# A change to a kernel

A Trainium2 kernel in raw Bass. Each change is traced through the code before it is run; then its result is given, and at the end why.

## The inputs

From the reference program:

~~~python
kernel_name = 'mk_seq_postln_d1_jaxref_r8_c4c50a'
~~~

The reference program's inputs, by name, type and shape:

~~~text
L0_attn_x: float32 [2, 1024, 256]
L0_attn_w_aq: float32 [4, 4, 256, 128]
L0_attn_w_ak: float32 [4, 256, 128]
L0_attn_w_av: float32 [4, 256, 128]
L0_attn_w_ao: float32 [4, 4, 128, 256]
L0_ffn_gate_w: float32 [256, 64]
L0_ffn_bias: float32 [64]
L0_ffn_w_gate: float32 [64, 256, 96]
L0_ffn_w_up: float32 [64, 256, 96]
L0_ffn_w_down: float32 [64, 96, 256]
L0_ffn_ws_gate: float32 [256, 96]
L0_ffn_ws_up: float32 [256, 96]
L0_ffn_ws_down: float32 [96, 256]
~~~

## The kernel

This version passes the check below. Parts that the changes do not touch are left out, as marked.

~~~python
from contextlib import ExitStack
import numpy as np
import concourse.bass as bass
from concourse import mybir
ALU = mybir.AluOpType
ACT = mybir.ActivationFunctionType
AX_X = mybir.AxisListType.X
F32 = mybir.dt.float32
F32R = mybir.dt.float32r
BF16 = mybir.dt.bfloat16
U32 = mybir.dt.uint32
P = 128
B, T, M = 2, 1024, 256
G, H, D = 4, 4, 128
NT = T // P
TILES = B * NT
MC = M // P
HD = H * D
NEG = -1e30
EPS = 1e-5
E, K, F = 64, 6, 96
EG, KG = 8, 4
SCALE = 2.5
CAP = 2 * (256 * K // E)
PAIRS = E // 2
WB = 8
ROUNDS = PAIRS // WB
EB = 4
FB = 4
HALF = P // 2
TOKENS = B * T
W_AT, S_AT, T_AT, ROW = M, M + K, M + 2 * K, M + 16
FAR = 1.0e5
UNITS = TILES * G
HEADS = UNITS * H
PTB = 3
LAG = 2
SUM_LINKS = 4
EXPERT_LINKS = 6
RING = 3
XB = 3
BLOCKS = ["K", "V", 0, 1, 2, 3]
def blocks(u):
    return u // G % NT + 1
def schedule():
    seq, waiting = [], []
    def product():
        u, j = waiting.pop(0)
        if j == 0:
            seq.append(("linv", u))
        seq.append(("pv", u, j))
        if j == blocks(u) - 1:
            seq.append(("omul", u))
    def lagging(n):
        u, h = divmod(n, H)
        for j in range(-(-h * blocks(u) // H), -(-(h + 1) * blocks(u) // H)):
            seq.append(("ptrans", u, j))
            waiting.append((u, j))
            if len(waiting) > LAG:
                product()
            yield j
    def drain(below):
        while waiting and waiting[0][0] < below:
            product()
    def misc(i, g, h):
        out = {(0, 0): [("qkt", i, 1)], (0, 1): [("proj", i, 2)], (1, 0): [("qkt", i, 2)],
               (1, 1): [("proj", i, 3)], (2, 0): [("qkt", i, 3)]}.get((g, h), [])[:]
        p, n = i - 1, i + 1
        if n < TILES:
            out += {(1, 3): [("xt", n)], (2, 1): [("proj", n, "K")]}.get((g, h), [])
            if n % NT:
                out += {(2, 3): [("qkt", n, "K"), ("proj", n, 0)], (3, 1): [("qkt", n, 0), ("proj", n, 1)],
# ... lines 73 to 82 left out
    for n in range(HEADS):
# ... lines 84 to 96 left out
        before = n - late
        first = True
        if before >= 0 and before // (NT * G * H) == n // (NT * G * H):
            for _ in lagging(before):
                if first:
# ... lines 102 to 111 left out
    drain(UNITS)
    p = TILES - 1
    seq += [("pick", p - 1, 6), ("pick", p - 1, 7), ("count", p - 1), ("place", p - 1)]
    seq += [(s, p) for s in ("outproj", "norm", "x1t", "rtr")] + [("pick", p, 0), ("ht", p), ("pick", p, 1), ("sd", p)]
    seq += [("pick", p, n) for n in range(2, 8)] + [("count", p), ("place", p)]
    return seq
RINGED = ("xt", "proj", "qkt", "ptrans", "linv", "outproj", "x1t", "rtr", "ht", "count", "sd")
def ring_places(seq):
    places, n = {}, 0
    for s in seq:
        if s[0] in RINGED:
            places[s] = (n % RING, n // RING)
            n += 1
    return places, [len(range(r, n, RING)) for r in range(RING)]
SEQ = schedule()
PLACE, TURNS = ring_places(SEQ)
PT_AT = {s[1:]: n for n, s in enumerate(s for s in SEQ if s[0] == "ptrans")}
PT_ALL = len(PT_AT)
PROJ_AT = {s[1:]: n for n, s in enumerate(s for s in SEQ if s[0] == "proj")}
ROPE_AT = {k: n for n, k in enumerate(k for k in PROJ_AT if k[1] != "V")}
QKT_AT = {s[1:]: n for n, s in enumerate(s for s in SEQ if s[0] == "qkt")}
assert [s[1:] for s in SEQ if s[0] == "qkt"] == list(ROPE_AT)
def build(nc, x, w_aq, w_ak, w_av, w_ao, gate_w, bias, w_gate, w_up, w_down, ws_gate, ws_up, ws_down,
          rope_cos, rope_sin, out):
    slot_rows = nc.dram_tensor("slot_rows", (E * HALF, ROW), F32, kind="Internal").ap()
    expert_rows = nc.dram_tensor("expert_rows", (TOKENS * K, M), F32, kind="Internal").ap()
    z_rows = nc.dram_tensor("z_rows", (TOKENS, M), F32, kind="Internal").ap()
    xf = x.rearrange("b t m -> (b t) m")
    of = out.rearrange("b t m -> (b t) m")
    with ExitStack() as ctx:
        def sb(name, shape, dt, where=ctx):
            return where.enter_context(nc.sbuf_tensor(name, shape, dt))
        def sem(name):
            return ctx.enter_context(nc.semaphore(name))
# ... lines 146 to 153 left out
        pool_cell = sb("pool_cell", [P, 1], F32)
        dve_cell = sb("dve_cell", [P, 1], F32)
        held = sb("held", [1, 8], F32)
        bias_sb = sb("bias_sb", [P, E], F32)
        blank = sb("blank", [P, ROW], F32)
        token = sb("token", [P, 1], F32)
        taken = sb("taken", [P, E], BF16)
        wr_hi = sb("wr_hi", [P, MC, 256], F32R)
        wr_lo = sb("wr_lo", [P, MC, 256], F32R)
        wsd_hi = sb("wsd_hi", [F, M], F32R)
        wsd_lo = sb("wsd_lo", [F, M], F32R)
# ... lines 165 to 170 left out
        v_sb = sb("v_sb", [P, NT, G * D], F32, att)
# ... lines 172 to 175 left out
        cos_sb = sb("cos_sb", [P, NT, D // 2], F32, att)
        sin_sb = sb("sin_sb", [P, NT, D // 2], F32, att)
# ... lines 178 to 180 left out
        q_cos = sb("q_cos", [P, H, 2, D // 2], F32, att)
        q_sin = sb("q_sin", [P, H, 2, D // 2], F32, att)
# ... lines 183 to 187 left out
        ot = sb("ot", [P, G, HD], F32, att)
# ... lines 189 to 250 left out
        fout = sb("fout", [P, FB, M], F32, exp)
        exp.close()
        s_ps = ctx.enter_context(nc.psum_tensor("s_ps", [P, 2, T], F32))
        o_ps = ctx.enter_context(nc.psum_tensor("o_ps", [P, 512], F32))
        ring = ctx.enter_context(nc.psum_tensor("ring", [P, RING, 512], F32))
        const_ready = sem("const_ready")
        pool_own = sem("pool_own")
        w_loaded = [sem(f"w_loaded{n}") for n in range(6)]
        wo_loaded = sem("wo_loaded")
        wr_loaded = sem("wr_loaded")
        wsd_loaded = sem("wsd_loaded")
        table_loaded = sem("table_loaded")
        bias_loaded = sem("bias_loaded")
        whi_ready = sem("whi_ready")
        wlo_ready = sem("wlo_ready")
        wlo_pool_ready = sem("wlo_pool_ready")
        wmisc_hi_ready = sem("wmisc_hi_ready")
        wmisc_lo_ready = sem("wmisc_lo_ready")
        picked = sem("picked")
        slot_now_ready = sem("slot_now_ready")
        hid_e_ready = sem("hid_e_ready")
        htr_ready = sem("htr_ready")
# ... lines 273 to 279 left out
        xt_hi_ready = sem("xt_hi_ready")
        proj_ready = sem("proj_ready")
        rot_ready = sem("rot_ready")
        qkt_ready = sem("qkt_ready")
        qk_hi_ready = sem("qk_hi_ready")
        scores_ready = sem("scores_ready")
        max_ready = sem("max_ready")
        probs_ready = sem("probs_ready")
# ... lines 288 to 331 left out
        def score_cols(n):
            few = blocks(n // H) <= 4
            start = 512 * (n // 2 % 2) if few else 0
            return slice(start, start + blocks(n // H) * P)
        def scores_used(n):
            few = blocks(n // H) <= 4 and (n < 2 or blocks((n - 2) // H) <= 4)
            return n - 3 if few else n - 1
        def at(b, per, n):
            return b * per + n
        w_raw = probs[:, :, :, :].rearrange("p s h t -> p (s h t)")[:, 0:6 * H * MC * D].rearrange(
            "p (n x) -> p n x", n=6)
        w_hi_f = w_hi[:, :, :, :, :].rearrange("p n h c d -> p n (h c d)")
        w_lo_f = w_lo[:, :, :, :, :].rearrange("p n h c d -> p n (h c d)")
        raw_r = v_sb[:, 0, :].rearrange("p (c n) -> p c n", c=MC)
        raw_d = v_sb[0:F, 1, 0:M]
        PASSES = ((0, 0), (0, 1), (1, 0))
        def read(eng, step):
            r, turn = PLACE[step]
            eng.wait_ge(ring_read[r], turn + 1)
        def reader(ins, step):
            ins.then_inc(ring_read[PLACE[step][0]], 1)
        def bank(step):
            return ring[:, PLACE[step][0], :]
        def used(eng, semaphore, n):
            if not (isinstance(n, int) and n <= 0):
                eng.wait_ge(semaphore, n)
        @block.sync
        def _(sp):
            def load_x(i):
                sp.dma_start(x_sb[:, i % XB, :], xf[i * P:(i + 1) * P, :]).then_inc(x_loaded[i % XB], 16)
            load_x(0)
            for n, name in enumerate(BLOCKS):
                src = {"K": w_ak, "V": w_av}.get(name)
                src = w_aq[name] if src is None else src
                sp.dma_start(w_raw[:, n, :].rearrange("p (h y) -> p h y", h=H),
                             src.rearrange("h (p c) d -> p h (c d)", c=MC)).then_inc(w_loaded[n], 16)
                if n == 0:
                    sp.dma_start(cos_sb[:, :, :], rope_cos.rearrange("(n p) d -> p n d", p=P)).then_inc(table_loaded, 16)
                    sp.dma_start(sin_sb[:, :, :], rope_sin.rearrange("(n p) d -> p n d", p=P)).then_inc(table_loaded, 16)
            sp.dma_start(raw_r[:, :, 0:E], gate_w.rearrange("(p c) e -> p c e", c=MC)).then_inc(wr_loaded, 16)
            sp.dma_start(raw_r[:, :, E:E + F], ws_gate.rearrange("(p c) e -> p c e", c=MC)).then_inc(wr_loaded, 16)
            sp.dma_start(raw_r[:, :, E + F:], ws_up.rearrange("(p c) e -> p c e", c=MC)).then_inc(wr_loaded, 16)
            sp.dma_start(raw_d, ws_down).then_inc(wsd_loaded, 16)
            load_x(1)
            sp.dma_start(wo[:, :, :], w_ao.rearrange("g h d m -> d (g h) m")).then_inc(wo_loaded, 16)
            sp.dma_start(bias_sb[:, :], bias.rearrange("(a e) -> a e", a=1).to_broadcast([P, E])).then_inc(bias_loaded, 16)
            sp.wait_ge(const_ready, 1)
            sp.dma_start(slot_rows.rearrange("(p n) r -> p n r", p=P),
                         blank[:, :].rearrange("p (a r) -> p a r", a=1).to_broadcast([P, E * HALF // P, ROW])
                         ).then_inc(blank_stored, 16)
            def blank_experts(i):
                sp.dma_start(expert_rows[i * P * K:(i + 1) * P * K, :].rearrange("(p n) m -> p n m", p=P),
                             blank[:, 0:M].rearrange("p (a r) -> p a r", a=1).to_broadcast([P, K, M])
                             ).then_inc(experts_blank, 16)
            for s in SEQ:
                if s[0] == "xt" and 1 <= s[1] < TILES - 1:
                    i = s[1] + 1
                    if i >= XB:
                        sp.wait_ge(var_ready, i - XB + 1)
                    load_x(i)
                if s[0] == "proj" and s[2] == 3:
                    sp.wait_ge(proj_ready, PROJ_AT[s[1:]] + 1)
                    blank_experts(s[1])
                if s[0] == "sd":
# ... lines 396 to 398 left out
            sp.wait_ge(z_stored, 16 * TILES)
            sp.wait_ge(proj_ready, len(PROJ_AT))
            def load_pair(n, k):
                for a, w in enumerate((w_gate, w_up)):
                    sp.dma_start(wgu[:, k, :, a, :, :].rearrange("p e c f -> p e (c f)"),
                                 w[bass.ds(2 * n, 2), :, :].rearrange("e (p c) f -> p e (c f)", c=MC)
                                 ).then_inc(experts_loaded[k], 16)
                sp.dma_start(wdn[:, k, :, :], w_down[bass.ds(2 * n, 2), :, :].rearrange("e f m -> f e m")
                             ).then_inc(experts_loaded[k], 16)
            def load_slots(n, k):
                sp.dma_start(srow[:, k, :], slot_rows[bass.ds(n * P, P), :]).then_inc(srow_loaded[k], 16)
# ... lines 410 to 423 left out
            def sums(t, k):
                used(sp, fvar_ready, t - FB + 1)
                sp.dma_start(yk[:, k, :, :], expert_rows[bass.ds(t * P * K, P * K), :].rearrange(
                    "(p k) m -> p k m", k=K)).then_inc(yk_loaded[k], 16)
                sp.dma_start(zf[:, k, :], z_rows[bass.ds(t * P, P), :]).then_inc(zf_loaded[k], 16)
            def store(t, k):
                sp.wait_ge(fout_ready, t + 1)
                sp.dma_start(of[bass.ds(t * P, P), :], fout[:, k, :]).then_inc(out_stored[k], 16)
# ... lines 432 to 442 left out
        def _(pool):
            own = [0]
            def link(ins):
                own[0] += 1
                ins.then_inc(pool_own, 1)
                pool.wait_ge(pool_own, own[0])
            link(pool.memset(blank[:, :], 0.0))
            pool.memset(blank[:, S_AT:S_AT + K], -1.0).then_inc(const_ready, 1)
            link(pool.memset(ident[:, :], 0.0))
            link(pool.affine_select(out=ident[:, :], in_=ident[:, :], compare_op=ALU.not_equal, fill=1.0, base=0,
                                    pattern=[[-1, P]], channel_multiplier=1))
            link(pool.tensor_copy(ident_bf[:, :], ident[:, :]))
            link(pool.memset(causal_bf[:, :], 0.0))
            link(pool.affine_select(out=causal_bf[:, :], in_=causal_bf[:, :], compare_op=ALU.is_ge, fill=NEG, base=0,
                                    pattern=[[-1, P]], channel_multiplier=1))
            link(pool.memset(before_bf[:, :], 0.0))
            link(pool.affine_select(out=before_bf[:, :], in_=before_bf[:, :], compare_op=ALU.is_ge, fill=1.0, base=0,
                                    pattern=[[-1, P]], channel_multiplier=1))
            link(pool.memset(ones_bf[:, :], 1.0))
            link(pool.memset(minus_half[:, :], -0.5))
            link(pool.memset(taken[:, :], 0.0))
            link(pool.memset(row[:, :, :], 0.0))
            link(pool.iota(iota_e[:, :], pattern=[[1, E]], base=0, channel_multiplier=0,
                           allow_small_or_imprecise_dtypes=True))
            link(pool.iota(choice_far[:, :], pattern=[[1, K]], base=-int(FAR), channel_multiplier=0,
                           allow_small_or_imprecise_dtypes=True))
            pool.iota(token[:, :], pattern=[[0, 1]], base=-P, channel_multiplier=1,
                      allow_small_or_imprecise_dtypes=True).then_inc(const_ready, 1)
            for n in (4, 5):
                pool.wait_ge(whi_ready, n + 1)
                pool.tensor_tensor(w_lo_f[:, n, :], w_raw[:, n, :], w_hi_f[:, n, :].bitcast(F32), ALU.subtract
                                   ).then_inc(wlo_pool_ready, 1)
            def stand(n):
                used(pool, stood, n)
                pool.tensor_tensor(pool_cell[:, 0:1], minus_half[:, :], minus_half[:, :], ALU.mult).then_inc(stood, 1)
            for s in SEQ:
                if s[0] == "proj" and s[2] != "V":
                    n = ROPE_AT[s[1:]]
                    read(pool, s)
                    if n >= 1:
                        pool.wait_ge(qkt_ready, n)
                    pool.tensor_tensor(q_rot[:, :, 0, :], q_cos[:, :, 0, :], q_sin[:, :, 1, :], ALU.subtract)
                    pool.tensor_tensor(q_rot[:, :, 1, :], q_cos[:, :, 1, :], q_sin[:, :, 0, :], ALU.add
                                       ).then_inc(rot_ready, 1)
                if s[0] == "outproj":
                    pool.wait_ge(var_ready, s[1] + 1)
                    pool.tensor_tensor(rstd[:, :], var_eps[:, :], minus_half[:, :], ALU.pow).then_inc(rstd_ready, 1)
                if s[0] == "place":
# ... lines 491 to 494 left out
                    for k in range(K):
                        pool.indirect_dma_start(
                            slot_rows[:, :], bass.IndirectOffsetOnAxis(ap=slot_u[:, i % 2, k:k + 1], axis=0),
                            row[:, i % 2, :], None, bounds_check=E * HALF - 1, oob_is_err=False
                        ).then_inc(scattered[i % 2], 16)
            def send(n, k):
                pool.wait_ge(goal_ready, n + 1)
                pool.wait_ge(erow_ready, n + 1)
                stand(n)
                pool.indirect_dma_start(
                    expert_rows[:, :], bass.IndirectOffsetOnAxis(ap=goal_u[:, k % EB:k % EB + 1], axis=0),
                    erow[:, k % EB, :], None, bounds_check=TOKENS * K - 1, oob_is_err=False
                ).then_inc(erow_sent[k % EB], 16)
# ... lines 508 to 514 left out
            def half(r, k):
                pool.wait_ge(yk_loaded[k], at(r, 16, 16))
                pool.tensor_tensor(yk[:, k, 0:3, :], yk[:, k, 0:3, :], yk[:, k, 3:6, :], ALU.add).then_inc(half_ready, 1)
            def deviation(r, k):
                pool.wait_ge(fvar_ready, at(r, FB, k + 1))
                pool.tensor_tensor(frs[:, k, :], fve[:, k, :], minus_half[:, :], ALU.pow).then_inc(frs_ready, 1)
# ... lines 521 to 524 left out
                        deviation(r, k - 1)
                deviation(r, FB - 1)
        @block.scalar
        def _(act):
            def split(hi, raw):
                return act.activation(hi, raw, ACT.Copy)
            for n in range(6):
                act.wait_ge(w_loaded[n], 16)
                split(w_hi_f[:, n, :], w_raw[:, n, :]).then_inc(whi_ready, 1)
            act.wait_ge(wr_loaded, 48)
            split(wr_hi[:, :, :], raw_r).then_inc(wmisc_hi_ready, 1)
            act.wait_ge(wsd_loaded, 16)
            split(wsd_hi[:, :], raw_d).then_inc(wmisc_hi_ready, 1)
            act.wait_ge(wmisc_lo_ready, 2)
            for s in SEQ:
                kind = s[0]
                if kind == "xt":
                    act.wait_ge(xt_ready, s[1] + 1)
                    if s[1] >= 1:
                        act.wait_ge(proj_ready, 6 * s[1])
                    split(xt_hi[:, :, :], bank(s)[:, 0:MC * P].rearrange("p (c t) -> p c t", c=MC)
                          ).then_inc(xt_hi_ready, 1)
                if kind == "proj" and s[2] == "V":
                    act.wait_ge(proj_ready, PROJ_AT[s[1:]] + 1)
                    if s[1] == NT:
                        act.wait_ge(pv_done, PT_ALL // B)
                    reader(act.activation(v_sb[:, s[1] % NT, :], bank(s), ACT.Copy), s)
                if kind == "qkt":
                    i, name = s[1:]
                    act.wait_ge(qkt_ready, QKT_AT[s[1:]] + 1)
                    if name == "K":
                        if i == NT:
                            act.wait_ge(scores_ready, HEADS // B)
                        c = i % NT * P
                        dst, src = kt_hi[:, :, c:c + P], bank(s).rearrange("p (g t) -> p g t", g=G)
                    else:
                        u = i * G + name
                        dst, src = qt_hi[:, u % 2, :], bank(s)
                        if u >= 2:
                            act.wait_ge(scores_ready, H * (u - 1))
                    split(dst, src).then_inc(qk_hi_ready, 1)
                if kind == "exp":
                    u, h = s[1:]
                    n = u * H + h
                    act.wait_ge(max_ready, n + 1)
                    if u < 2:
                        act.wait_ge(wlo_ready, 4)
                        act.wait_ge(wlo_pool_ready, 2)
                    else:
                        act.wait_ge(ptrans_ready, PT_AT[(u - 2, blocks(u - 2) - 1)] + 1)
                        act.wait_ge(inv_ready, u - 1)
                    act.activation(probs[:, u % 2, h, 0:blocks(u) * P], s_ps[:, n % 2, score_cols(n)], ACT.Exp,
                                   bias=neg_max[:, n % 8:n % 8 + 1],
                                   accum_out=row_sum[:, u % 2, h:h + 1]).then_inc(probs_ready, 1)
                if kind == "ptrans":
                    n = PT_AT[s[1:]]
                    act.wait_ge(ptrans_ready, n + 1)
                    if n >= PTB:
                        act.wait_ge(pv_done, n - PTB + 1)
                    reader(act.activation(pt[:, n % PTB, :], bank(s), ACT.Copy), s)
                if kind == "linv":
                    u = s[1]
                    act.wait_ge(linv_ready, u + 1)
                    if u >= 1:
                        act.wait_ge(o_ready, u)
                    reader(act.activation(inv_row[:, :], bank(s), ACT.Copy), s)
                if kind == "x1t":
                    act.wait_ge(x1t_ready, s[1] + 1)
# ... lines 593 to 601 left out
                if kind == "ht":
                    act.wait_ge(ht_ready, s[1] + 1)
                    if s[1] >= 1:
                        act.wait_ge(sd_ready, s[1])
                    split(ht_hi[:, :], bank(s)[0:F, 0:P]).then_inc(ht_hi_ready, 1)
            act.wait_ge(attention_left, 1)
            def slots_in(n, k):
                act.wait_ge(st_ready, n + 1)
                used(act, gu_ready, n - 1)
                act.activation(sxt[:, k % 2, :, :], s_ps[:, k % 2, 0:MC * P].rearrange("p (c s) -> p c s", c=MC),
                               ACT.Copy).then_inc(sxt_ready, 1)
            def gate_exp(n, k):
                act.wait_ge(gu_ready, n + 1)
                used(act, hid_e_ready, n)
                act.activation(gexp[:, :], s_ps[:, k % 2, 512:512 + F], ACT.Exp, scale=-1.0
                               ).then_inc(gexp_ready, 1)
            def hidden_in(r, k):
                n, k = at(r, WB, k), k % WB
                act.wait_ge(htr_ready, n + 1)
                used(act, dn_ready, n - 1)
                act.activation(hid_t[:, k % 2, :], ring[0:F, 2, 0:P], ACT.Copy).then_inc(hid_t_ready, 1)
            def rows_out(r, k):
                n, r, k = at(r, WB, k), r + k // WB, k % WB
                act.wait_ge(dn_ready, n + 1)
                used(act, erow_sent[k % EB], at(r, 16 * WB // EB, 16 * (k // EB)))
                act.activation(erow[:, k % EB, :], ring[:, k % 2, 0:M], ACT.Copy, scale=slot_w[:, k:k + 1]
                               ).then_inc(erow_ready, 1)
            def expert_round(r, last=False):
                for k in range(WB):
                    n = at(r, WB, k)
                    if not (last and k == WB - 1):
                        slots_in(n + 1, k + 1)
                    gate_exp(n, k)
                    if k >= 2 or not isinstance(r, int) or r > 0:
                        rows_out(r, k - 2)
                    if k >= 1 or not isinstance(r, int) or r > 0:
                        hidden_in(r, k - 1)
# ... lines 639 to 646 left out
            def scale(r, k):
                n = at(r, FB, k)
                act.wait_ge(nmr_ready, n + 1)
                used(act, out_stored[k], at(r, 16, 0))
                act.activation(fout[:, k, :], ysum[:, k, :], ACT.Identity, bias=nmr[:, k, :], scale=frs[:, k, :]
                               ).then_inc(fout_ready, 1)
            for k in range(FB):
# ... lines 654 to 657 left out
        @block.tensor
        def _(pe):
            def begin(step):
                r, turn = PLACE[step]
                if turn >= 1:
                    pe.wait_ge(ring_read[r], turn)
            pe.wait_ge(const_ready, 2)
            for s in SEQ:
                kind = s[0]
                if kind in RINGED:
                    begin(s)
                if kind == "xt":
                    i = s[1]
                    pe.wait_ge(x_loaded[i % XB], 16 * (i // XB + 1))
                    xc = x_sb[:, i % XB, :].rearrange("t (p c) -> t c p", c=MC)
                    for c in range(MC):
                        ins = pe.transpose(bank(s)[:, c * P:(c + 1) * P], xc[:, c, :], ident[:, :])
                    ins.then_inc(xt_ready, 1)
                if kind == "proj":
                    i, name = s[1:]
                    n = BLOCKS.index(name)
                    read(pe, ("xt", i))
                    pe.wait_ge(whi_ready, n + 1)
                    if n < 4:
                        pe.wait_ge(wlo_ready, n + 1)
                    else:
                        pe.wait_ge(wlo_pool_ready, n - 3)
                    for c in range(MC):
                        for xp, wp in PASSES:
                            ins = pe.matmul(bank(s), (xt_hi, xt_lo)[xp][:, c, :], (w_hi, w_lo)[wp][:, n, :, c, :],
                                            start=(c == 0 and xp == wp == 0), stop=(c == MC - 1 and xp == 1))
                    ins.then_inc(proj_ready, 1)
                if kind == "qkt":
                    pe.wait_ge(rot_ready, QKT_AT[s[1:]] + 1)
                    for h in range(H):
                        ins = pe.transpose(bank(s)[:, h * P:(h + 1) * P],
                                           q_rot[:, h, :, :].rearrange("p a d -> p (a d)"), ident[:, :])
                    ins.then_inc(qkt_ready, 1)
                if kind == "score":
                    u, h = s[1:]
                    (i, g), n = divmod(u, G), u * H + h
                    read(pe, ("qkt", i, g))
                    if h == 0:
                        read(pe, ("qkt", i, "K"))
                    heads_done = scores_used(n)
                    if heads_done > 0:
# ... lines 704 to 724 left out
                if kind == "pv":
# ... lines 726 to 732 left out
                    pe.matmul(o_ps[:, :], v_sb[:, j, g * D:(g + 1) * D], pt[:, n % PTB, :],
                              start=(j == 0), stop=(j == blocks(u) - 1)).then_inc(pv_done, 1)
                if kind == "linv":
                    u = s[1]
# ... lines 737 to 756 left out
                if kind == "rtr":
                    read(pe, ("x1t", s[1]))
                    pe.wait_ge(wmisc_lo_ready, 2)
                    for c in range(MC):
                        for xp, wp in PASSES:
# ... lines 762 to 780 left out
            def slots_t(r, k):
                n, r, k = at(r, WB, k), r + k // WB, k % WB
                pe.wait_ge(srow_loaded[k], at(r, 16, 16))
                used(pe, sxt_ready, n - 1)
                xc = srow[:, k, 0:M].rearrange("t (p c) -> t c p", c=MC)
                for c in range(MC):
                    ins = pe.transpose(s_ps[:, k % 2, c * P:(c + 1) * P], xc[:, c, :], ident[:, :])
                ins.then_inc(st_ready, 1)
            def gate_up(r, k):
                n = at(r, WB, k)
                pe.wait_ge(experts_loaded[k], at(r, 48, 48))
                pe.wait_ge(sxt_ready, n + 1)
                used(pe, hid_e_ready, n - 1)
                for e in range(2):
                    half = slice(e * HALF, (e + 1) * HALF)
                    for c in range(MC):
                        ins = pe.matmul(s_ps[half, k % 2, 512:512 + 2 * F], sxt[:, k % 2, c, half],
                                        wgu[:, k, e, :, c, :], start=(c == 0), stop=(c == MC - 1))
                ins.then_inc(gu_ready, 1)
            def hidden_t(r, k):
                n, k = at(r, WB, k), k % WB
                pe.wait_ge(hid_e_ready, n + 1)
                used(pe, hid_t_ready, n)
                pe.transpose(ring[0:F, 2, 0:P], hid_e[:, k % 2, :], ident[:, :]).then_inc(htr_ready, 1)
            def down(r, k):
                n, k = at(r, WB, k), k % WB
                pe.wait_ge(hid_t_ready, n + 1)
                used(pe, erow_ready, n - 1)
                for e in range(2):
                    half = slice(e * HALF, (e + 1) * HALF)
                    ins = pe.matmul(ring[half, k % 2, 0:M], hid_t[:, k % 2, half], wdn[:, k, e, :],
                                    start=True, stop=True)
                ins.then_inc(dn_ready, 1)
            def expert_round(r, last=False):
                for k in range(WB):
                    if not (last and k == WB - 1):
                        slots_t(r, k + 1)
                    gate_up(r, k)
                    if k >= 2 or not isinstance(r, int) or r > 0:
                        down(r, k - 2)
                    if k >= 1 or not isinstance(r, int) or r > 0:
                        hidden_t(r, k - 1)
            slots_t(0, 0)
# ... lines 824 to 828 left out
            hidden_t(ROUNDS - 1, WB - 1)
            down(ROUNDS - 1, WB - 1)
        @block.vector
        def _(dve):
            def low(lo, raw, hi):
                return dve.tensor_tensor(lo, raw, hi.bitcast(F32), ALU.subtract)
            for n in range(4):
                dve.wait_ge(whi_ready, n + 1)
                low(w_lo_f[:, n, :], w_raw[:, n, :], w_hi_f[:, n, :]).then_inc(wlo_ready, 1)
            dve.wait_ge(wmisc_hi_ready, 2)
            low(wr_lo[:, :, :], raw_r, wr_hi[:, :, :]).then_inc(wmisc_lo_ready, 1)
            low(wsd_lo[:, :], raw_d, wsd_hi[:, :]).then_inc(wmisc_lo_ready, 1)
            dve.wait_ge(bias_loaded, 16)
            dve.wait_ge(const_ready, 2)
            dve.wait_ge(table_loaded, 32)
            links = [0]
            def later(ins):
                links[0] += 1
                ins.then_inc(dve_own, 1)
            def settled():
                dve.wait_ge(dve_own, links[0])
            def after(ins):
                later(ins)
                settled()
            def hold(n):
                dve.tensor_copy(held[0:1, n:n + 1], minus_half[0:1, :])
            def wide(ap, n):
                return ap.rearrange("p (a x) -> p a x", a=1).to_broadcast([P, n, ap.shape[1]])
            def each(ap, n):
                return ap.rearrange("p (x a) -> p x a", a=1).to_broadcast([P, ap.shape[1], n])
            for s in SEQ:
                kind = s[0]
                if kind == "xt":
                    dve.wait_ge(xt_hi_ready, s[1] + 1)
                    reader(low(xt_lo[:, :, :], bank(s)[:, 0:MC * P].rearrange("p (c t) -> p c t", c=MC),
                               xt_hi[:, :, :]), s)
                if kind == "proj" and s[2] != "V":
                    i, n = s[1], ROPE_AT[s[1:]]
                    dve.wait_ge(proj_ready, PROJ_AT[s[1:]] + 1)
                    if n >= 1:
                        dve.wait_ge(rot_ready, n)
                    src = bank(s).rearrange("p (x d) -> p x d", d=D // 2)
                    dve.tensor_tensor(q_cos[:, :, :, :].rearrange("p h a d -> p (h a) d"), src,
                                      wide(cos_sb[:, i % NT, :], 2 * H), ALU.mult)
                    reader(dve.tensor_tensor(q_sin[:, :, :, :].rearrange("p h a d -> p (h a) d"), src,
                                             wide(sin_sb[:, i % NT, :], 2 * H), ALU.mult), s)
                if kind == "qkt":
                    i, name = s[1:]
                    dve.wait_ge(qk_hi_ready, QKT_AT[s[1:]] + 1)
                    if name == "K":
                        kt_cols = slice(i % NT * P, (i % NT + 1) * P)
                        reader(low(kt_lo[:, :, kt_cols], bank(s).rearrange("p (g t) -> p g t", g=G),
                                   kt_hi[:, :, kt_cols]), s)
                    else:
                        u = i * G + name
                        reader(low(qt_lo[:, u % 2, :], bank(s), qt_hi[:, u % 2, :]), s)
                if kind == "score":
                    u, h = s[1:]
                    n = u * H + h
                    dve.wait_ge(scores_ready, n + 1)
                    dve.tensor_reduce(neg_max[:, n % 8:n % 8 + 1], s_ps[:, n % 2, score_cols(n)], AX_X, ALU.max,
                                      negate=True).then_inc(max_ready, 1)
                if kind == "ptrans" and s[2] == 0:
                    u = s[1]
                    dve.wait_ge(probs_ready, H * (u + 1))
# ... lines 894 to 896 left out
                if kind == "omul":
                    u = s[1]
                    i, g = divmod(u, G)
                    read(dve, ("linv", u))
                    dve.wait_ge(pv_done, PT_AT[(u, blocks(u) - 1)] + 1)
                    if i >= 1:
                        dve.wait_ge(attn_ready, i)
                    dve.tensor_tensor(ot[:, g, :], o_ps[:, :], inv_row[:, :], ALU.mult).then_inc(o_ready, 1)
                if kind == "outproj":
                    i = s[1]
# ... lines 907 to 912 left out
                if kind == "norm":
# ... lines 914 to 917 left out
                    dve.tensor_scalar(row[:, i % 2, 0:M], y_sb[:, :], mean_var[:, 0:1], rstd[:, 0:1],
                                      ALU.subtract, ALU.mult).then_inc(x1_ready, 1)
                    after(dve.tensor_scalar(token[:, :], token[:, :], float(P), None, ALU.add))
                    dve.tensor_copy(row[:, i % 2, T_AT:T_AT + 1], token[:, :])
                if kind == "x1t":
                    dve.wait_ge(x1t_hi_ready, s[1] + 1)
                    reader(low(x1t_lo[:, :, :], bank(s)[:, 0:MC * P].rearrange("p (c t) -> p c t", c=MC),
                               x1t_hi[:, :, :]), s)
                if kind == "rtr":
# ... lines 927 to 930 left out
                    after(dve.reciprocal(sig[:, :], sig[:, :]))
                    after(dve.tensor_tensor(hid[:, :], bank(s)[:, E:E + F], sig[:, E:], ALU.mult))
                    reader(dve.tensor_tensor(hid[:, :], bank(s)[:, E + F:E + 2 * F], hid[:, :], ALU.mult), s)
                if kind == "pick":
                    i, part = s[1:]
                    settled()
                if kind == "pick" and part == 0:
                    after(dve.tensor_tensor(biased[:, :], sig[:, 0:E], bias_sb[:, :], ALU.add))
                    for n in range(EG - 1):
                        dve.max(top2[:, n, :], biased[:, n * 8:(n + 1) * 8])
                    later(dve.max(top2[:, EG - 1, :], biased[:, E - 8:]))
                if kind == "pick" and part == 1:
                    after(dve.tensor_tensor(group[:, :], top2[:, :, 0], top2[:, :, 1], ALU.add))
                    later(dve.max(group_top[:, :], group[:, :]))
                if kind == "pick" and part == 2:
                    after(dve.max_index(group_at[:, :], group_top[:, :], group[:, :]))
                    later(dve.tensor_copy(group_atf[:, :], group_at[:, :]))
                if kind == "pick" and part == 3:
                    after(dve.tensor_tensor(kept4[:, :, :], each(iota_e[:, 0:EG], KG),
                                            wide(group_atf[:, 0:KG], EG), ALU.is_equal))
                    later(dve.tensor_reduce(kept[:, :], kept4[:, :, :], AX_X, ALU.add))
                if kind == "pick" and part == 4:
                    dve.tensor_tensor(open_[:, :].rearrange("p (g e) -> p g e", g=EG),
                                      biased[:, :].rearrange("p (g e) -> p g e", g=EG),
                                      each(kept[:, :], E // EG), ALU.mult)
                    after(dve.tensor_scalar(barred[:, :], kept[:, :], 1.0, -NEG, ALU.subtract, ALU.mult))
                    later(dve.tensor_tensor(open_[:, :].rearrange("p (g e) -> p g e", g=EG),
                                            open_[:, :].rearrange("p (g e) -> p g e", g=EG),
# ... lines 959 to 991 left out
                if kind == "place":
# ... lines 993 to 999 left out
                    after(dve.scalar_tensor_tensor(row[:, i % 2, S_AT:S_AT + K], top_atf[:, 0:K], float(HALF),
                                                             pos6[:, :], ALU.mult, ALU.add))
                    dve.tensor_copy(slot_u[:, i % 2, :], row[:, i % 2, S_AT:S_AT + K]).then_inc(placed, 1)
            dve.wait_ge(placed, TILES)
            dve.tensor_copy(dve_cell[:, :], pos6[:, 0:1]).then_inc(attention_left, 1)
            dve.wait_ge(slot_now_ready, 1)
            links[0] = 0
            def after2(r, ins):
                links[0] += 1
                ins.then_inc(dve_own2, 1)
                return at(r, EXPERT_LINKS * WB, links[0])
            def need(mark):
                dve.wait_ge(dve_own2, mark)
            def expert_round(r):
                links[0] = 0
                for k in range(WB):
# ... lines 1016 to 1041 left out
                    used(dve, htr_ready, n - 1)
                    dve.tensor_tensor(hid_e[:, k % 2, :], gate_up[:, F:], gsig[:, :], ALU.mult).then_inc(hid_e_ready, 1)
                assert links[0] == EXPERT_LINKS * WB, links[0] / WB
            expert_round(0)
            with dve.Fori(1, ROUNDS) as r:
                expert_round(r)
            def add(r, ins):
                links[0] += 1
                ins.then_inc(fin_own, 1)
                dve.wait_ge(fin_own, at(r, SUM_LINKS * FB, links[0]))
            def add_up(r, k):
                t = at(r, FB, k)
                dve.wait_ge(half_ready, t + 1)
                dve.wait_ge(zf_loaded[k], at(r, 16, 16))
                used(dve, fout_ready, t - FB + 1)
                dve.tensor_tensor(ysum[:, k, :], yk[:, k, 0, :], zf[:, k, :], ALU.add)
                add(r, dve.tensor_tensor(yk[:, k, 1, :], yk[:, k, 1, :], yk[:, k, 2, :], ALU.add))
                add(r, dve.tensor_tensor(ysum[:, k, :], ysum[:, k, :], yk[:, k, 1, :], ALU.add))
                add(r, dve.bn_stats(fstats[:, :], ysum[:, k, :]))
                hold(k)
                add(r, dve.bn_aggr(fmv[:, k, :], fstats[:, :]))
                dve.tensor_scalar(fve[:, k, :], fmv[:, k, 1:2], EPS, None, ALU.add).then_inc(fvar_ready, 1)
            def shift(r, k):
                dve.wait_ge(frs_ready, at(r, FB, k + 1))
                dve.tensor_scalar(nmr[:, k, :], fmv[:, k, 0:1], -1.0, frs[:, k, 0:1], ALU.mult, ALU.mult
                                  ).then_inc(nmr_ready, 1)
            def final_round(r):
                links[0] = 0
                for k in range(FB):
                    add_up(r, k)
                    if k:
                        shift(r, k - 1)
                shift(r, FB - 1)
                assert links[0] == SUM_LINKS * FB, links
# ... lines 1076 to 1078 left out
_INS = ["L0_attn_x", "L0_attn_w_aq", "L0_attn_w_ak", "L0_attn_w_av", "L0_attn_w_ao", "L0_ffn_gate_w", "L0_ffn_bias",
        "L0_ffn_w_gate", "L0_ffn_w_up", "L0_ffn_w_down", "L0_ffn_ws_gate", "L0_ffn_ws_up", "L0_ffn_ws_down"]
def rope_tables():
    half = D // 2
    freqs = np.power(10000.0, -np.arange(half) / half).astype(np.float32)
    angles = (np.arange(T, dtype=np.float32)[:, None] * freqs[None, :]).astype(np.float64)
    scale = float(D) ** -0.25
    return (np.cos(angles) * scale).astype(np.float32), (np.sin(angles) * scale).astype(np.float32)
def kernel(**inputs):
# ... lines 1088 to 1093 left out
    for name, a in [(n, np.ascontiguousarray(inputs[n])) for n in _INS] + [("rope_cos", cos), ("rope_sin", sin)]:
        arrays[f"in_{name}_dram"] = a
        args.append(nc.dram_tensor(f"in_{name}_dram", a.shape, _mybir.dt.from_np(a.dtype), kind="ExternalInput").ap())
    args.append(nc.dram_tensor("out_0_dram", (B, T, M), F32, kind="ExternalOutput").ap())
# ... lines 1098 to 1101 left out
~~~

## The check

Each version is built for the chip and then run in the instruction-level simulator with its race detector on. The run must end, and the outputs must be finite and agree with the reference within bounds. A version can fail by a data race, a semaphore race, a deadlock, NaN or inf, wrong values, a read of memory that it has not written, or a refusal by the build. The simulator fills memory that was never written with NaN and refuses most reads of bytes that still belong to an earlier tile.

## Change 1, to the kernel above

~~~diff
--- before.py
+++ after.py
@@ -39,14 +39,17 @@
 EXPERT_LINKS = 6
 RING = 3
 XB = 3
+POOL_TILES = (3, 4, 5, 6, 7)
 BLOCKS = ["K", "V", 0, 1, 2, 3]
+SPLIT_AT = {("xt", 0): ["K"], ("qkt", 0, "K"): [0], ("qkt", 0, 0): [1, "V"], ("score", 0, 0): [2, 3]}
+BLOCKS_IN_TURN = [n for names in SPLIT_AT.values() for n in names]
 def blocks(u):
     return u // G % NT + 1
 def schedule():
     seq, waiting = [], []
     def product():
         u, j = waiting.pop(0)
-        if j == 0:
+        if j == blocks(u) - 1:
             seq.append(("linv", u))
         seq.append(("pv", u, j))
         if j == blocks(u) - 1:
@@ -115,6 +118,8 @@
     seq += [(s, p) for s in ("outproj", "norm", "x1t", "rtr")] + [("pick", p, 0), ("ht", p), ("pick", p, 1), ("sd", p)]
     seq += [("pick", p, n) for n in range(2, 8)] + [("count", p), ("place", p)]
     return seq
+def by_pool(step):
+    return step[1] % NT in POOL_TILES
 RINGED = ("xt", "proj", "qkt", "ptrans", "linv", "outproj", "x1t", "rtr", "ht", "count", "sd")
 def ring_places(seq):
     places, n = {}, 0
@@ -254,6 +259,7 @@
         o_ps = ctx.enter_context(nc.psum_tensor("o_ps", [P, 512], F32))
         ring = ctx.enter_context(nc.psum_tensor("ring", [P, RING, 512], F32))
         const_ready = sem("const_ready")
+        ident_ready = sem("ident_ready")
         pool_own = sem("pool_own")
         w_loaded = [sem(f"w_loaded{n}") for n in range(6)]
         wo_loaded = sem("wo_loaded")
@@ -261,9 +267,8 @@
         wsd_loaded = sem("wsd_loaded")
         table_loaded = sem("table_loaded")
         bias_loaded = sem("bias_loaded")
-        whi_ready = sem("whi_ready")
-        wlo_ready = sem("wlo_ready")
-        wlo_pool_ready = sem("wlo_pool_ready")
+        whi_ready = [sem(f"whi_ready{n}") for n in range(6)]
+        wlo_ready = [sem(f"wlo_ready{n}") for n in range(6)]
         wmisc_hi_ready = sem("wmisc_hi_ready")
         wmisc_lo_ready = sem("wmisc_lo_ready")
         picked = sem("picked")
@@ -342,8 +347,8 @@
             "p (n x) -> p n x", n=6)
         w_hi_f = w_hi[:, :, :, :, :].rearrange("p n h c d -> p n (h c d)")
         w_lo_f = w_lo[:, :, :, :, :].rearrange("p n h c d -> p n (h c d)")
-        raw_r = v_sb[:, 0, :].rearrange("p (c n) -> p c n", c=MC)
-        raw_d = v_sb[0:F, 1, 0:M]
+        raw_r = ot[:, 0, :].rearrange("p (c n) -> p c n", c=MC)
+        raw_d = ot[0:F, 1, 0:M]
         PASSES = ((0, 0), (0, 1), (1, 0))
         def read(eng, step):
             r, turn = PLACE[step]
@@ -352,6 +357,8 @@
             ins.then_inc(ring_read[PLACE[step][0]], 1)
         def bank(step):
             return ring[:, PLACE[step][0], :]
+        def wide(ap, n):
+            return ap.rearrange("p (a x) -> p a x", a=1).to_broadcast([P, n, ap.shape[1]])
         def used(eng, semaphore, n):
             if not (isinstance(n, int) and n <= 0):
                 eng.wait_ge(semaphore, n)
@@ -360,7 +367,8 @@
             def load_x(i):
                 sp.dma_start(x_sb[:, i % XB, :], xf[i * P:(i + 1) * P, :]).then_inc(x_loaded[i % XB], 16)
             load_x(0)
-            for n, name in enumerate(BLOCKS):
+            for name in BLOCKS_IN_TURN:
+                n = BLOCKS.index(name)
                 src = {"K": w_ak, "V": w_av}.get(name)
                 src = w_aq[name] if src is None else src
                 sp.dma_start(w_raw[:, n, :].rearrange("p (h y) -> p h y", h=H),
@@ -372,9 +380,9 @@
             sp.dma_start(raw_r[:, :, E:E + F], ws_gate.rearrange("(p c) e -> p c e", c=MC)).then_inc(wr_loaded, 16)
             sp.dma_start(raw_r[:, :, E + F:], ws_up.rearrange("(p c) e -> p c e", c=MC)).then_inc(wr_loaded, 16)
             sp.dma_start(raw_d, ws_down).then_inc(wsd_loaded, 16)
+            sp.dma_start(bias_sb[:, :], bias.rearrange("(a e) -> a e", a=1).to_broadcast([P, E])).then_inc(bias_loaded, 16)
             load_x(1)
             sp.dma_start(wo[:, :, :], w_ao.rearrange("g h d m -> d (g h) m")).then_inc(wo_loaded, 16)
-            sp.dma_start(bias_sb[:, :], bias.rearrange("(a e) -> a e", a=1).to_broadcast([P, E])).then_inc(bias_loaded, 16)
             sp.wait_ge(const_ready, 1)
             sp.dma_start(slot_rows.rearrange("(p n) r -> p n r", p=P),
                          blank[:, :].rearrange("p (a r) -> p a r", a=1).to_broadcast([P, E * HALF // P, ROW])
@@ -446,11 +454,12 @@
                 own[0] += 1
                 ins.then_inc(pool_own, 1)
                 pool.wait_ge(pool_own, own[0])
-            link(pool.memset(blank[:, :], 0.0))
-            pool.memset(blank[:, S_AT:S_AT + K], -1.0).then_inc(const_ready, 1)
             link(pool.memset(ident[:, :], 0.0))
             link(pool.affine_select(out=ident[:, :], in_=ident[:, :], compare_op=ALU.not_equal, fill=1.0, base=0,
                                     pattern=[[-1, P]], channel_multiplier=1))
+            pool.memset(pool_cell[:, :], 0.0).then_inc(ident_ready, 1)
+            link(pool.memset(blank[:, :], 0.0))
+            pool.memset(blank[:, S_AT:S_AT + K], -1.0).then_inc(const_ready, 1)
             link(pool.tensor_copy(ident_bf[:, :], ident[:, :]))
             link(pool.memset(causal_bf[:, :], 0.0))
             link(pool.affine_select(out=causal_bf[:, :], in_=causal_bf[:, :], compare_op=ALU.is_ge, fill=NEG, base=0,
@@ -468,10 +477,6 @@
                            allow_small_or_imprecise_dtypes=True))
             pool.iota(token[:, :], pattern=[[0, 1]], base=-P, channel_multiplier=1,
                       allow_small_or_imprecise_dtypes=True).then_inc(const_ready, 1)
-            for n in (4, 5):
-                pool.wait_ge(whi_ready, n + 1)
-                pool.tensor_tensor(w_lo_f[:, n, :], w_raw[:, n, :], w_hi_f[:, n, :].bitcast(F32), ALU.subtract
-                                   ).then_inc(wlo_pool_ready, 1)
             def stand(n):
                 used(pool, stood, n)
                 pool.tensor_tensor(pool_cell[:, 0:1], minus_half[:, :], minus_half[:, :], ALU.mult).then_inc(stood, 1)
@@ -481,6 +486,12 @@
                     read(pool, s)
                     if n >= 1:
                         pool.wait_ge(qkt_ready, n)
+                    if by_pool(s):
+                        i = s[1] % NT
+                        raw = q_cos[:, :, :, :].rearrange("p h a d -> p (h a) d")
+                        link(pool.tensor_tensor(q_sin[:, :, :, :].rearrange("p h a d -> p (h a) d"), raw,
+                                                wide(sin_sb[:, i, :], 2 * H), ALU.mult))
+                        link(pool.tensor_tensor(raw, raw, wide(cos_sb[:, i, :], 2 * H), ALU.mult))
                     pool.tensor_tensor(q_rot[:, :, 0, :], q_cos[:, :, 0, :], q_sin[:, :, 1, :], ALU.subtract)
                     pool.tensor_tensor(q_rot[:, :, 1, :], q_cos[:, :, 1, :], q_sin[:, :, 0, :], ALU.add
                                        ).then_inc(rot_ready, 1)
@@ -528,15 +539,16 @@
         def _(act):
             def split(hi, raw):
                 return act.activation(hi, raw, ACT.Copy)
-            for n in range(6):
-                act.wait_ge(w_loaded[n], 16)
-                split(w_hi_f[:, n, :], w_raw[:, n, :]).then_inc(whi_ready, 1)
-            act.wait_ge(wr_loaded, 48)
-            split(wr_hi[:, :, :], raw_r).then_inc(wmisc_hi_ready, 1)
-            act.wait_ge(wsd_loaded, 16)
-            split(wsd_hi[:, :], raw_d).then_inc(wmisc_hi_ready, 1)
-            act.wait_ge(wmisc_lo_ready, 2)
             for s in SEQ:
+                for name in SPLIT_AT.get(s, []):
+                    n = BLOCKS.index(name)
+                    act.wait_ge(w_loaded[n], 16)
+                    split(w_hi_f[:, n, :], w_raw[:, n, :]).then_inc(whi_ready[n], 1)
+                if s == ("score", 0, 0):
+                    act.wait_ge(wr_loaded, 48)
+                    split(wr_hi[:, :, :], raw_r).then_inc(wmisc_hi_ready, 1)
+                    act.wait_ge(wsd_loaded, 16)
+                    split(wsd_hi[:, :], raw_d).then_inc(wmisc_hi_ready, 1)
                 kind = s[0]
                 if kind == "xt":
                     act.wait_ge(xt_ready, s[1] + 1)
@@ -549,6 +561,12 @@
                     if s[1] == NT:
                         act.wait_ge(pv_done, PT_ALL // B)
                     reader(act.activation(v_sb[:, s[1] % NT, :], bank(s), ACT.Copy), s)
+                if kind == "proj" and s[2] != "V" and by_pool(s):
+                    n = ROPE_AT[s[1:]]
+                    act.wait_ge(proj_ready, PROJ_AT[s[1:]] + 1)
+                    if n >= 1:
+                        act.wait_ge(rot_ready, n)
+                    reader(act.activation(q_cos[:, :, :, :].rearrange("p h a d -> p (h a d)"), bank(s), ACT.Copy), s)
                 if kind == "qkt":
                     i, name = s[1:]
                     act.wait_ge(qkt_ready, QKT_AT[s[1:]] + 1)
@@ -568,8 +586,8 @@
                     n = u * H + h
                     act.wait_ge(max_ready, n + 1)
                     if u < 2:
-                        act.wait_ge(wlo_ready, 4)
-                        act.wait_ge(wlo_pool_ready, 2)
+                        for n in range(6):
+                            act.wait_ge(wlo_ready[n], 1)
                     else:
                         act.wait_ge(ptrans_ready, PT_AT[(u - 2, blocks(u - 2) - 1)] + 1)
                         act.wait_ge(inv_ready, u - 1)
@@ -661,9 +679,11 @@
                 r, turn = PLACE[step]
                 if turn >= 1:
                     pe.wait_ge(ring_read[r], turn)
-            pe.wait_ge(const_ready, 2)
+            pe.wait_ge(ident_ready, 1)
             for s in SEQ:
                 kind = s[0]
+                if s == ("score", 0, 0):
+                    pe.wait_ge(const_ready, 2)
                 if kind in RINGED:
                     begin(s)
                 if kind == "xt":
@@ -677,11 +697,7 @@
                     i, name = s[1:]
                     n = BLOCKS.index(name)
                     read(pe, ("xt", i))
-                    pe.wait_ge(whi_ready, n + 1)
-                    if n < 4:
-                        pe.wait_ge(wlo_ready, n + 1)
-                    else:
-                        pe.wait_ge(wlo_pool_ready, n - 3)
+                    pe.wait_ge(wlo_ready[n], 1)
                     for c in range(MC):
                         for xp, wp in PASSES:
                             ins = pe.matmul(bank(s), (xt_hi, xt_lo)[xp][:, c, :], (w_hi, w_lo)[wp][:, n, :, c, :],
@@ -832,15 +848,6 @@
         def _(dve):
             def low(lo, raw, hi):
                 return dve.tensor_tensor(lo, raw, hi.bitcast(F32), ALU.subtract)
-            for n in range(4):
-                dve.wait_ge(whi_ready, n + 1)
-                low(w_lo_f[:, n, :], w_raw[:, n, :], w_hi_f[:, n, :]).then_inc(wlo_ready, 1)
-            dve.wait_ge(wmisc_hi_ready, 2)
-            low(wr_lo[:, :, :], raw_r, wr_hi[:, :, :]).then_inc(wmisc_lo_ready, 1)
-            low(wsd_lo[:, :], raw_d, wsd_hi[:, :]).then_inc(wmisc_lo_ready, 1)
-            dve.wait_ge(bias_loaded, 16)
-            dve.wait_ge(const_ready, 2)
-            dve.wait_ge(table_loaded, 32)
             links = [0]
             def later(ins):
                 links[0] += 1
@@ -852,21 +859,31 @@
                 settled()
             def hold(n):
                 dve.tensor_copy(held[0:1, n:n + 1], minus_half[0:1, :])
-            def wide(ap, n):
-                return ap.rearrange("p (a x) -> p a x", a=1).to_broadcast([P, n, ap.shape[1]])
             def each(ap, n):
                 return ap.rearrange("p (x a) -> p x a", a=1).to_broadcast([P, ap.shape[1], n])
+            dve.wait_ge(const_ready, 2)
             for s in SEQ:
+                for name in SPLIT_AT.get(s, []):
+                    n = BLOCKS.index(name)
+                    dve.wait_ge(whi_ready[n], 1)
+                    low(w_lo_f[:, n, :], w_raw[:, n, :], w_hi_f[:, n, :]).then_inc(wlo_ready[n], 1)
+                if s == ("score", 0, 0):
+                    dve.wait_ge(wmisc_hi_ready, 2)
+                    low(wr_lo[:, :, :], raw_r, wr_hi[:, :, :]).then_inc(wmisc_lo_ready, 1)
+                    low(wsd_lo[:, :], raw_d, wsd_hi[:, :]).then_inc(wmisc_lo_ready, 1)
+                    dve.wait_ge(wmisc_lo_ready, 2)
                 kind = s[0]
                 if kind == "xt":
                     dve.wait_ge(xt_hi_ready, s[1] + 1)
                     reader(low(xt_lo[:, :, :], bank(s)[:, 0:MC * P].rearrange("p (c t) -> p c t", c=MC),
                                xt_hi[:, :, :]), s)
-                if kind == "proj" and s[2] != "V":
+                if kind == "proj" and s[2] != "V" and not by_pool(s):
                     i, n = s[1], ROPE_AT[s[1:]]
                     dve.wait_ge(proj_ready, PROJ_AT[s[1:]] + 1)
                     if n >= 1:
                         dve.wait_ge(rot_ready, n)
+                    if n == 0:
+                        dve.wait_ge(table_loaded, 32)
                     src = bank(s).rearrange("p (x d) -> p x d", d=D // 2)
                     dve.tensor_tensor(q_cos[:, :, :, :].rearrange("p h a d -> p (h a) d"), src,
                                       wide(cos_sb[:, i % NT, :], 2 * H), ALU.mult)
@@ -935,6 +952,8 @@
                     i, part = s[1:]
                     settled()
                 if kind == "pick" and part == 0:
+                    if i == 0:
+                        dve.wait_ge(bias_loaded, 16)
                     after(dve.tensor_tensor(biased[:, :], sig[:, 0:E], bias_sb[:, :], ALU.add))
                     for n in range(EG - 1):
                         dve.max(top2[:, n, :], biased[:, n * 8:(n + 1) * 8])
~~~

### Trace

1. The diff, in order:
   - New constants: POOL_TILES, SPLIT_AT and BLOCKS_IN_TURN.
   - `schedule`: `linv` moves from a unit's first `pv` to its last.
   - New `by_pool`; new semaphore `ident_ready`; `whi_ready` and `wlo_ready` become lists of six, and `wlo_pool_ready` goes.
   - `raw_r` and `raw_d` move from `v_sb` to `ot`; `wide` moves outward.
   - SP: weights load in the order K,0,1,V,2,3; the bias load comes earlier.
   - Pool: ident is built first, `pool_cell` is set, weight lows go, and rope products for tiles 3..7 write `q_sin` and `q_cos`.
   - ACT: splits move into the SEQ loop, the `wmisc_lo_ready` wait goes, projections are copied into `q_cos`, and `exp` waits in a loop over six semaphores.
   - PE: waits `ident_ready`, then `const_ready` at score (0,0), and one `wlo_ready[n]` per projection.
   - DVE: lows move into SEQ, and the table and bias waits move.

2. SPLIT_AT against uses. The names are K, 0, 1, V, 2, 3, all six once. ACT increments `whi_ready[n]` to 1, DVE waits 1 and increments `wlo_ready[n]` to 1, and PE waits 1. PE's low wait covers the high part, because DVE's low followed `whi_ready[n]`. Each list semaphore has one increment, so no count can be met by the wrong block.

3. Does moving `linv` let `omul` read too early? `omul` still follows in SEQ with `read(dve, ("linv", u))` and `pv_done`. ACT's copy waits `o_ready` u, set by the earlier `omul`. For units with blocks(u)=1, first and last `pv` coincide, so their linv position is unchanged; longer units now take that same position. With LAG = 2, `linv(u)` can follow ptrans of u+1. The guard on DVE's inverse is in left-out lines 894 to 896, and the `pv` waits in 726 to 732; neither is judged.

4. Raw weights in `ot`. DMA writes them, ACT reads after `wr_loaded` 48 and `wsd_loaded` 16, and DVE reads and then executes `dve.wait_ge(wmisc_lo_ready, 2)`. The first other writer of `ot` is DVE's `omul`, later in the same stream; ACT's reads are covered by DVE's `wmisc_hi_ready` 2. The removed ACT wait protected `v_sb`, which no longer holds raw data. That closes.

5. Pool start. `ident` is linked before the `pool_cell` memset that increments `ident_ready`, so PE transposes see it complete. `const_ready` still counts blank, then token, and the blank fill is linked before its -1 columns. DVE waits 2 before its loop, while PE waits 2 at score (0,0), ahead of score and ptrans.

6. Pool rope. For tile 3, ACT waits `proj_ready` and `rot_ready` n, then copies the bank into `q_cos` (SBUF, which Pool may read; PSUM it may not touch, as the Trainium skill's PSUM page states). Pool's `read(pool, s)` waits for that copy. The product into `q_sin` is linked, then the in-place cosine product is linked, then the two combinations run. The next writer, ACT or DVE, waits `rot_ready`, which the later combination increments. The sequence crosses no Pool cores by partition, and successive reads stay on the core's own partitions. The tables were awaited by DVE at n = 0, and Pool inherits that through the earlier `read`. Closed.

7. The `exp` hunk. Before it stands `n = u * H + h` and `act.wait_ge(max_ready, n + 1)`. The new lines are `for n in range(6): act.wait_ge(wlo_ready[n], 1)`. Does anything after the loop use n? Yes: `s_ps[:, n % 2, score_cols(n)]` and `bias=neg_max[:, n % 8:n % 8 + 1]`. For u < 2 the loop leaves n = 5, since no line restores it.

8. First trip, u=0, h=0. The wait is `max_ready` 1, for head 0. The read should be `s_ps[:, 0, 0:128]` with bias column 0. Now n=5: n % 2 = 1, blocks(5//4) = 1, and start = 512*(5//2 % 2) = 512*(2 % 2) = 0. The operand is `s_ps[:, 1, 0:128]` with bias column 5.

9. Who writes `s_ps[:, 1, 0:128]`? Score head 1: n=1, start = 512*(1//2 % 2) = 0, half 1. `scores_used(1)` = -2, so `if heads_done > 0` gives it no wait on an earlier exp. ACT has waited only for max 1, which orders score 0 alone. Nothing orders PE's write for head 1 with ACT's read, in either direction: a data race on the same bank and the same bytes. PE can issue head 1 while DVE still holds lows and the max of head 0, so the overlap is ordinary.

10. Bias column 5 is written by DVE at head 5. `scores_used(5)` = 2 holds score 5 behind earlier exps if the left-out wait after `heads_done` counts finished exps. Then at exp 0 the column still holds unwritten NaN. So an unwritten operand and NaN are met at the same instruction.

11. Middle and last trips of the affected range. h=3, n=3 reads head 1's or head 5's area instead of columns 512 onward of half 1. Only true n=5 (u=1, h=1) has the right operands. At n=7 it still uses 5. From u=2 the else branch leaves n alone, so the fault covers seven of eight early heads.

12. Remaining places. The w_raw area in `probs` is still guarded by all six low waits. `bias_loaded` is waited at pick 0 of tile 0, before `bias_sb` is read. Growth in memory is none beyond semaphores: 13 new minus 3 old.

13. Weighing. The overwritten n is on the executed path of the first exp. The unordered PE write and ACT read of `s_ps` half 1 exists on every schedule, and PE's head 1 is likely written before exp 0 runs, so the race detector should stop there. The unwritten `neg_max` column, NaN in the probabilities, and otherwise wrong values stand behind it. The forecast is a data race at the first exp, with a NaN report the nearest alternative.

Verdict before the run: it fails with a data race (chance of passing: 2 in 100).

### Result

The version failed with a data race.

~~~text
PsumBankConflict: PSUM bank conflict (core 0): Activation READ(s_ps) and the earlier PE WRITE(s_ps) both use PSUM bank 2, partitions 0-31, and nothing orders them: the earlier instruction is PE instruction #46 and engine Activation is only synchronized with PE instructions through #38.
Prior Instruction I-4675 :  PE Matmult out=[dt.float32@s_ps_set+1024:[[2048, 128], [1, 128]]] in=[dt.bfloat16@causal_bf_set:[[128, 128], [1, 128]], dt.bfloat16@ident_bf_set:[[128, 128], [1, 128]]] start_tensor_calc=False stop_tensor_calc=True tile_size=(128, 128) tile_position=(0, 0)  update:S[scores_ready]++1
Current Instruction I-1559 : ACT Activation wait:S[wlo_ready5]>=1 out=[dt.float32@probs_set:[[8192, 128], [1, 128]], dt.float32@row_sum_set:[[8, 128], [1, 1]]] in=[dt.float32@s_ps_set+1024:[[2048, 128], [1, 128]], dt.float32@neg_max_set+5:[[8, 128], [1, 1]], 1, 0] func=ActivationFunctionType.Exp  update:S[probs_ready]++1
~~~

## Trying a fix

Steps 7 to 9 found this fault. The reused `n` is 5 in the `Exp`: that gives `s_ps_set+1024` and `neg_max_set+5`. PE #46, likely head 1's score, lies beyond #38, the PE instruction through which Activation is synchronized. The wait loop needs its own name.

~~~diff
--- before.py
+++ after.py
@@ -587,6 +587,6 @@
                     act.wait_ge(max_ready, n + 1)
                     if u < 2:
-                        for n in range(6):
-                            act.wait_ge(wlo_ready[n], 1)
+                        for block_n in range(6):
+                            act.wait_ge(wlo_ready[block_n], 1)
                     else:
                         act.wait_ge(ptrans_ready, PT_AT[(u - 2, blocks(u - 2) - 1)] + 1)
~~~

With `n` kept as `u * H + h`, each early `Exp` reads the half, columns and bias that its `max_ready` wait covers, and all six `wlo_ready` waits still guard `probs`. The other reassignments of `n` precede no stale use. No count or space changes. What the early stop may have hidden is the moved `linv` against left-out lines, the Pool products, and the order of the first projections; a pass is likely. Chance of passing: 86 in 100.

The patched version passed the check.

The pass confirms that, with its own name for the loop variable, the early `Exp` calls run clean in the simulator; the patched version was not run on a chip. The patch cures the fault: `n` again names the head, and all six waits stay. It adds no wait and takes back no part of the change. In no other printed place does an operand take an `n` that was rebound for another purpose. The hunks beside it were not tested alone.

## Why change 1 failed

The deciding rule comes from the message and the Trainium skill's PSUM page: accesses of two engines to one bank and quadrant must be ordered. Before the change, two single waits left `n` intact, so the max that ACT awaited belonged to the head it read.

A chip would be harmed: of the eight heads with u < 2, six would read the score area of heads 1 and 5 in place of their own and seven would take a wrong bias column, as the code shows, and the PSUM page has colliding reads returning wrong data (not run).

The trace in hindsight. The forecast was right. Steps 7 to 9 decided it, and they hold.

Step 10's second fault, bias column 5 read before DVE writes it, had no run of its own, because the bank conflict stopped the run first. The patched version reads column `n % 8` of its own head and lacks it.

Step 3 left lines 894 to 896 and 726 to 732 unjudged, and step 10 made its claim depend on the left-out wait after `heads_done`. The pass of the patched version shows the `linv`, `ot`, rope and start-up changes clean together in the simulator, not each one alone.

To carry over. When a single wait becomes a loop over a list of semaphores, check whether the loop variable rebinds a name that later lines still use, for example for buffer halves, columns or counts.
